# A change to a kernel

A Trainium2 kernel in raw Bass. Each change is traced through the code before it is run; then its result is given, and at the end why.

## The inputs

From the reference program:

~~~python
kernel_name = 'mk_seq_postln_d1_jaxref_r8_af30f6'
~~~

The reference program's inputs, by name, type and shape:

~~~text
L0_attn_x: float32 [2, 512, 256]
L0_attn_W_qkvz: float32 [256, 12288]
L0_attn_W_ba: float32 [256, 64]
L0_attn_conv_w: float32 [8192, 4]
L0_attn_dt_bias: float32 [32]
L0_attn_A_log: float32 [32]
L0_attn_norm_w: float32 [128]
L0_attn_W_out: float32 [4096, 256]
L0_ffn_Wr: float32 [256, 12]
L0_ffn_br: float32 [12]
L0_ffn_w1: float32 [12, 256, 640]
L0_ffn_b1: float32 [12, 640]
L0_ffn_w2: float32 [12, 640, 256]
L0_ffn_b2: float32 [12, 256]
L0_ffn_Wp1: float32 [256, 128]
L0_ffn_bp1: float32 [128]
L0_ffn_Wp2: float32 [128, 1]
L0_ffn_bp2: float32 [1]
~~~

## The kernel

This version passes the check below. Parts that the changes do not touch are left out, as marked.

~~~python
from contextlib import ExitStack
from dataclasses import dataclass
from typing import Callable
import concourse.bass as bass
from concourse import mybir
from concourse.alu_op_type import AluOpType as ALU
F32 = mybir.dt.float32
F16 = mybir.dt.float16
BF16 = mybir.dt.bfloat16
I32 = mybir.dt.int32
U32 = mybir.dt.uint32
ACT = mybir.ActivationFunctionType
AX = mybir.AxisListType.X
P = 128
B, S, H = 2, 512, 256
NK, NV, D = 16, 32, 128
R = NV // NK
HT = H // P
M = B * S // P
CH = S // P
U = M * R
TAPS = 4
# ... lines 23 to 26 left out
LNBETA, GAMMA, KAPPA, TOTAL, LOGG_HIGH, LOGG_LOW = range(GATES)
E, TOPK, I = 12, 3, 640
IT = I // P
HP = H // 2
PARTS = [(0, 0), (0, 1), (1, 0)]
SCALE = 64.0
# ... lines 33 to 95 left out
GATE_BANKS = (4, 2)
# ... lines 97 to 273 left out
def attention(nc, ins, y_tok, const, ones, ident16, zero, bank, sb, sem, experts):
# ... lines 275 to 297 left out
    Z = sb("Z", [P, U, P])
# ... lines 299 to 321 left out
    half = sb("half", [P, U])
# ... lines 323 to 330 left out
    xT = Z[:].rearrange("p u t -> p (u t)").rearrange("p (a t) -> p a t", a=HT)
# ... lines 332 to 336 left out
    ba_in, const_in, mask_in, gate_in, acc_in, wq_in, wz_in, wo_in = map(sem, (
        "ba_in", "const_in", "mask_in", "gate_in", "acc_in", "wq_in", "wz_in", "wo_in"))
    xT_in = [sem(f"xT_in{b}") for b in range(B)]
    x16_high, x16_low, made, gate_step = map(sem, ("x16_high", "x16_low", "made", "gate_step"))
    qkv_high, qkv_low, z_high, z_low, out_high, out_low = map(sem, (
        "qkv_high", "qkv_low", "z_high", "z_low", "out_high", "out_low"))
    tap_in = [sem(f"tap_in{par}") for par in range(2)]
    oT_in = [sem(f"oT_in{g}") for g in range(4)]
    full = {b: sem(f"bank{b}_full") for b in range(2, 8)}
    free = {b: sem(f"bank{b}_free") for b in range(2, 8)}
    proj_full, tap0_done, tap_done, silu_done, sq_done, rs_ready = map(sem, (
        "proj_full", "tap0_done", "tap_done", "silu_done", "sq_done", "rs_ready"))
    scaled, cleared = sem("scaled"), sem("cleared")
    zeroed, clear_rows = experts.zeroed, experts.clear_rows
    unit_ready = sem("unit_ready")
    ss_ready, rs_sum = sem("ss_ready"), sem("rs_sum")
    gc_ready, gl_ready, p_ready, aT_ready, aH_ready, aL_ready, res_high = map(sem, (
        "gc_ready", "gl_ready", "p_ready", "aT_ready", "aH_ready", "aL_ready", "res_high"))
    kd_ready, sq_out, sum_done, rso_ready, gated, oo_high, oo_low = map(sem, (
# ... lines 356 to 359 left out
        last = {}
# ... lines 361 to 395 left out
    def sync(sp):
# ... lines 397 to 421 left out
        def clear():
            sp.wait_ge(cleared, 1)
            for rows in clear_rows:
                sp.dma_start(rows, zero[:].unsqueeze(1).broadcast_to([P, rows.shape[1], P])).then_inc(zeroed, 16)
        xT_dram = ins["xT"].rearrange("(a p) t -> p a t", p=P)
        sp.dma_start(w_ba, ins["W_ba"].rearrange("(a p) n -> p a n", p=P)).then_inc(ba_in, 16)
        sp.dma_start(xT[:, :, columns(0)], xT_dram[:, :, columns(0)]).then_inc(xT_in[0], 16)
        load(0, 0, "qkv")
        sp.dma_start(xT[:, :, columns(1)], xT_dram[:, :, columns(1)]).then_inc(xT_in[1], 16)
# ... lines 431 to 455 left out
    def tensor(pe):
        mm, turn = nc.tensor.matmul, nc.tensor.transpose
# ... lines 458 to 464 left out
        def gate_rows(b):
            for m in range(b * CH, (b + 1) * CH):
                for a in range(HT):
                    last = mm(bank[:, GATE_BANKS[0], m * 64:(m + 1) * 64], xT[:, a, m * P:(m + 1) * P], w_ba[:, a, :],
                              start=(a == 0), stop=(a == HT - 1))
            return last
        def gate_rest():
            pe.wait_ge(xT_in[1], 16)
            gate_rows(1).then_inc(gate_step, 1)
# ... lines 474 to 542 left out
        def start(n, par, g):
            pe.wait_ge(aH_ready, 4 * n + g + 1)
            out = take(n, "st", g)
            for j in range(4):
                at = slice(j * P, (j + 1) * P)
# ... lines 548 to 582 left out
        def residual(n, par, g):
# ... lines 584 to 586 left out
            for j in range(4):
                u, at = 4 * g + j, slice(j * P, (j + 1) * P)
# ... lines 589 to 599 left out
        def finish_z(n, par, g):
            is_free(pe, n, ("res", g), ("once", g), taking=("Z", g))
            out = take(n, "Z", g)
            for j in range(4):
                u, at = 4 * g + j, slice(j * P, (j + 1) * P)
# ... lines 605 to 675 left out
    def scalar(act):
        do = nc.scalar.activation
        def high_x(b):
            act.wait_ge(xT_in[b], 16)
            do(x16[:, 0, :, b * S:(b + 1) * S], xT[:, :, b * S:(b + 1) * S], ACT.Copy).then_inc(x16_high, 1)
        def second_half():
            high_x(1)
        def gate_terms():
            act.wait_ge(gate_step, 5)
            do(gsc[:, 2:4], gsc[:, 2:4], ACT.Exp, scale=-1.0).then_inc(gate_step, 1)
# ... lines 686 to 688 left out
            do(gsc[:, 2:4], gsc[:, 2:4], ACT.Ln, bias=1.0).then_inc(gate_step, 1)
        def gate_powers():
            act.wait_ge(gate_step, 13)
            for which in (GAMMA, KAPPA, TOTAL):
                if which == KAPPA:
                    src = kappa_arg
                else:
                    src = bank[:, GATE_BANKS[which == GAMMA], 0:256].rearrange("p (n u) -> p n u", n=NK)
                do(gates[:, :, which].rearrange("p n m r -> p n (m r)"), src, ACT.Exp).then_inc(gate_step, 1)
        high_x(0)
        def split(n, par, which):
            if which == "qkv":
# ... lines 701 to 703 left out
                do(qkv16[:, 0], w_qkv[:], ACT.Copy, scale=SCALE).then_inc(qkv_high, 1)
            elif which == "z":
                act.wait_ge(wz_in, 16 * n + 16)
                is_full(act, n, ("z", 3, 1))
                do(z16[:, 0], w_z[:], ACT.Copy, scale=SCALE).then_inc(z_high, 1)
            else:
# ... lines 710 to 713 left out
                do(out16[:, 0], w_out[:], ACT.Copy, scale=normw[:, 0:1]).then_inc(out_high, 1)
# ... lines 715 to 730 left out
        def silu(n, par, t):
            i = TILES.index(t)
            act.wait_ge(tap_done, 12 * n + 3 * i + 3)
            if t:
                do(con[:, i % 2], con[:, i % 2], ACT.Silu, scale=1.0 / SCALE).then_inc(silu_done, 1)
# ... lines 736 to 764 left out
        def decays(n, par, g):
# ... lines 766 to 770 left out
            for j in range(4):
                m, r = 2 * g + j // 2, j % 2
                last = do(decay[:, g % 2, j // 2, r], at_bank("decay", g)[:, j * P:(j + 1) * P], ACT.Exp,
                          bias=gc[:, par, LNBETA, m, r:r + 1])
            freed(last, "decay", g)
        def high_part(n, par, g):
            act.wait_ge(unit_ready, 4 * n + g + 1)
            is_full(act, n, ("res", g, 1))
            do(aH[:, 4 * g:4 * g + 4], aT[:, g % 2], ACT.Copy).then_inc(aH_ready, 1)
# ... lines 780 to 782 left out
        def turn_level(n, par, lh):
# ... lines 784 to 786 left out
            src = at_bank("turn", lh).rearrange("p (q b) -> p q b", b=b)
# ... lines 788 to 790 left out
        def residual(n, par, g):
            is_full(act, n, ("res", g), ("Z", g, 1))
            do(res0[:, g], quads(at_bank("res", g)), ACT.Copy, scale=-1.0).then_inc(res_high, 1)
# ... lines 794 to 804 left out
        def qs(n, par, c):
# ... lines 806 to 808 left out
            for b in range(B):
                for r in range(R):
                    at = slice((b * R + r) * P, (b * R + r + 1) * P)
                    last = do(qss[:, c % 2, b, r], at_bank("qs", c)[:, at], ACT.Copy,
                              scale=gc[:, par, GAMMA, b * CH + c, r:r + 1])
            freed(last, "qs", c)
        def solve(n, par, c):
            is_full(act, n, ("solve", c), ("pdl", c - 1) if c else ("pdl", CH - 1, 1))
            freed(do(dl[:].rearrange("p b r d -> p (b r d)"), at_bank("solve", c), ACT.Copy,
                     scale=-1.0 if c else 1.0), "solve", c)
# ... lines 819 to 838 left out
        def weigh(n, par, g):
# ... lines 840 to 842 left out
            do(oo16[:, g, 0], oo[:, 4 * g:4 * g + 4], ACT.Copy).then_inc(oo_high, 1)
# ... lines 844 to 853 left out
    def vector(dve):
        tt, ts, stt = nc.vector.tensor_tensor, nc.vector.tensor_scalar, nc.vector.scalar_tensor_tensor
        nc.vector.memset(ones[:], 1.0).then_inc(made, 1)
        def low_x(b):
            dve.wait_ge(x16_high, b + 1)
            at = slice(b * S, (b + 1) * S)
            tt(x16[:, 1, :, at], xT[:, :, at], x16[:, 0, :, at], ALU.subtract).then_inc(x16_low, 1)
        def second_half():
# ... lines 862 to 870 left out
            ts(normw[:], normw[:], SCALE, None, ALU.mult).then_inc(scaled, 1)
        both = gsc.rearrange("p i m n r -> p (i m n r)")
        arg, soft = both[:, 0:512], both[:, 512:1024]
        def gate_terms():
# ... lines 875 to 878 left out
            ts(gsc[:, 0], rows[:, :, :, 0:R], -1.0, None, ALU.mult).then_inc(gate_step, 1)
            bias = dtA[:, 0].rearrange("p (n r) -> p n r", n=NK).unsqueeze(1).broadcast_to([P, M, NK, R])
            tt(gsc[:, 1], rows[:, :, :, R:2 * R], bias, ALU.add).then_inc(gate_step, 1)
            dve.wait_ge(gate_step, 4)
            stt(out=soft, in0=arg, scalar=-1.0, in1=arg, op0=ALU.mult, op1=ALU.max).then_inc(gate_step, 1)
            dve.wait_ge(gate_step, 8)
            stt(out=soft, in0=arg, scalar=0.0, in1=soft, op0=ALU.max, op1=ALU.add).then_inc(gate_step, 1)
            ts(dtA[:, 1], dtA[:, 1], -1.0, None, ALU.mult).then_inc(gate_step, 1)
# ... lines 887 to 892 left out
        def gate_args():
            dve.wait_ge(gate_step, 12)
            dve.wait_ge(made, 2)
            tt(kappa_arg, bank[:, GATE_BANKS[1], 256:512].rearrange("p (n u) -> p n u", n=NK),
               gates[:, :, LNBETA].rearrange("p n m r -> p n (m r)"), ALU.add).then_inc(gate_step, 1)
            logg16 = logg_half[:, 0:NK * U]
            nc.vector.tensor_copy(lower16[:], lower)
            ts(logg16, logg_all, -60000.0, None, ALU.max).then_inc(made, 1)
# ... lines 901 to 903 left out
            stt(out=gates[:, :, LOGG_LOW].rearrange("p n m r -> p n (m r)"),
                in0=logg_all.rearrange("p (n u) -> p n u", n=NK), scalar=-60000.0,
                in1=logg16.rearrange("p (n u) -> p n u", n=NK), op0=ALU.max, op1=ALU.subtract).then_inc(made, 1)
# ... lines 907 to 909 left out
        def split(n, par, which):
            if which == "qkv":
                dve.wait_ge(qkv_high, n + 1)
                stt(out=qkv16[:, 1], in0=w_qkv[:], scalar=SCALE, in1=qkv16[:, 0],
                    op0=ALU.mult, op1=ALU.subtract).then_inc(qkv_low, 1)
            elif which == "z":
                dve.wait_ge(z_high, n + 1)
                stt(out=z16[:, 1], in0=w_z[:], scalar=SCALE, in1=z16[:, 0],
                    op0=ALU.mult, op1=ALU.subtract).then_inc(z_low, 1)
            else:
# ... lines 920 to 922 left out
                stt(out=out16[:, 1], in0=w_out[:], scalar=normw[:, 0:1], in1=out16[:, 0],
                    op0=ALU.mult, op1=ALU.subtract).then_inc(out_low, 1)
        def tap(n, par, t):
            i = TILES.index(t)
            dve.wait_ge(tap0_done, 4 * n + i + 1)
            for k in range(1, TAPS):
# ... lines 929 to 931 left out
                stt(out=out, in0=bank[:, 0:B, 0:S - k], scalar=taps[:, par, t, TAPS - 1 - k:TAPS - k],
                    in1=out, op0=ALU.mult, op1=ALU.add).then_inc(tap_done, 1)
# ... lines 934 to 986 left out
        def ks(n, par, c):
            is_full(dve, n, ("ks", c))
            for b in range(B):
                for r in range(R):
                    m = b * CH + c
                    at = slice((b * R + r) * P, (b * R + r + 1) * P)
# ... lines 993 to 996 left out
        def su(n, par, c):
# ... lines 998 to 1000 left out
            else:
                is_full(dve, n, ("su", c), ("qs", c))
                for b in range(B):
                    for r in range(R):
                        at = slice((b * R + r) * P, (b * R + r + 1) * P)
# ... lines 1006 to 1018 left out
        def sum_squares(n, par, c):
# ... lines 1020 to 1022 left out
            nc.vector.tensor_reduce(sso[:].rearrange("p (b c r) -> p b c r", b=B, c=CH)[:, :, c], sqo[:, c % 2],
                                    AX, ALU.add).then_inc(sum_done, 1)
            if c == CH - 1:
                dve.wait_ge(sum_done, 5 * n + CH)
                s = sso[:].rearrange("p (m r) -> p m r", r=R)
                stt(out=s, in0=s, scalar=1.0 / P, in1=epsw[:, par].unsqueeze(2).broadcast_to([P, M, R]),
                    op0=ALU.mult, op1=ALU.add).then_inc(sum_done, 1)
# ... lines 1030 to 1055 left out
    def gpsimd(pool):
        tt = nc.gpsimd.tensor_tensor
        nc.gpsimd.memset(zero[:], 0.0).then_inc(cleared, 1)
        nc.gpsimd.memset(floor[:], P * EPS)
        nc.gpsimd.memset(half[:], -0.5).then_inc(rso_ready, 1)
        pool.wait_ge(rso_ready, 1)
        pool.wait_ge(const_in, 16)
        def norm(n, par, t):
            pool.wait_ge(ss_ready, n + 1)
            is_free(pool, n, ("tok", 0, 1), ("tok", 1, 1))
            tt(rs[:], ss[:], floor[:], ALU.add).then_inc(rs_sum, 1)
            pool.wait_ge(rs_sum, n + 1)
            tt(rs[:], rs[:], half[:, 0:M], ALU.pow).then_inc(rs_ready, 1)
# ... lines 1069 to 1076 left out
        def weights(n, par, g):
            is_free(pool, n, ("decay", g), ("kk", g))
            is_full(pool, n, ("pdl", 2 * (g % 2) + 1, 2))
            tt(pT[:, par, 4 * g:4 * g + 4].rearrange("p (m r) d -> p m r d", m=2),
               kkm[:, g % 2, :, 1].unsqueeze(2).broadcast_to([P, 2, R, P]), decay[:, g % 2], ALU.mult)\
                .then_inc(p_ready, 1)
# ... lines 1083 to 1087 left out
        def low_part(n, par, g):
            pool.wait_ge(aH_ready, 4 * n + g + 1)
            tt(aL[:, 4 * g:4 * g + 4], aT[:, g % 2], aH[:, 4 * g:4 * g + 4], ALU.subtract).then_inc(aL_ready, 1)
        def decayed_keys(n, par, c):
# ... lines 1092 to 1095 left out
            tt(kd[:, c % 2],
               k_tok[:, par].rearrange("p (b c) d -> p b c d", b=B)[:, :, c].unsqueeze(2)
               .broadcast_to([P, B, R, P]),
               gc[:, par, KAPPA].rearrange("p (b c) r -> p b c r", b=B)[:, :, c].unsqueeze(3)
               .broadcast_to([P, B, R, P]), ALU.mult).then_inc(kd_ready, 1)
        def low_outputs(n, par, g):
            pool.wait_ge(oo_high, 4 * n + g + 1)
            tt(oo16[:, g, 1], oo[:, 4 * g:4 * g + 4], oo16[:, g, 0], ALU.subtract).then_inc(oo_low, 1)
        def power(n, par, _):
# ... lines 1105 to 1107 left out
            tt(rso[:], sso[:], half[:], ALU.pow).then_inc(rso_ready, 1)
        run(pool, {"sq1": norm, "gl": decay_operand, "pT": weights, "unit": unit_part, "aL": low_part, "kd": decayed_keys,
                   "low": low_outputs, "power": power})
    return sync, tensor, scalar, vector, gpsimd
SPARSE = (TOPK * B * S + E * (P - 1)) // P
DYN = SPARSE - E
W = HT * I
IOTA, TOKEN = slice(0, P), slice(P, P + M)
ROW, SPARE = slice(P + M, P + M + 1), slice(P + M + 1, P + M + 2)
BOUND = slice(P + M + 2, P + 2 * M + 1)
# ... lines 1118 to 1127 stand in the diff
HIDDEN_BANK, PHI_BANK = 4, 5
@dataclass
class Experts:
    load_early: Callable
    load: Callable
    load_next: Callable
    load_late: Callable
    high: Callable
    low: Callable
# ... lines 1137 to 1144 left out
def feed_forward(nc, ins, y, const, ones, ident16, bank, out_dram, sb, sem):
    wts = sb("wts", [P, E, 2, 2, W], F16)
    spare_w = sb("spare_w", [P, 2 * W])
# ... lines 1148 to 1153 left out
    index = sb("index", [P, INDEX])
    b1p = sb("b1p", [P, E, IT])
    wr = sb("wr", [P, HT, E])
    br = sb("br", [P, E])
    before = sb("before", [P, E, E])
    b1e = sb("b1e", [E, I])
    b2 = sb("b2", [E, H])
    b2_16 = sb("b2_16", [E, 2, H], F16)
    wp2 = sb("wp2", [P, 1])
    bp1 = sb("bp1", [P, 1])
# ... lines 1164 to 1169 stand in the diff
    tile_f = sb("tile_f", [P, DYN])
    tile_i = sb("tile_i", [P, DYN], I32)
    gsh = sb("gsh", [P, SPARSE])
    sums = sb("sums", [P, 2, E])
    share = sb("share", [P, E])
    extra = sb("extra", [P, E])
    first_of = sb("first_of", [P, E])
    gidx = sb("gidx", [P, SPARSE], I32)
    sidx = sb("sidx", [P, SPARSE], I32)
    pooled = sb("pooled", [P, HT, B])
    pr1 = sb("pr1", [P, B])
    phi = sb("phi", [P, B])
    y_room = sb("y_room", [P, 2 * W])
    room = sb("room", [P, 2 * W])
    hot = sb("hot", [P, 4 * I])
    xg = sb("xg", [P, GB, 2 * H], F16)
    xT = sb("xT", [P, XB, 2 * HT, P], F16)
    osb = sb("osb", [P, OB, H])
# ... lines 1188 to 1195 left out
    sel16 = sb("sel16", [P, M, E], F16)
    slot_f = sb("slot_f", [P, TOPK, M])
    slot_i = sb("slot_i", [P, 3, TOPK, M], I32)
    low_k = sb("low_k", [P, TOPK, M])
    tile_k = sb("tile_k", [P, TOPK, M])
    hi_tile = sb("hi_tile", [E, DYN])
    gate16 = sb("gate16", [P, 2, M, E], F16)
    y16 = y_room[:, 0:M * H].bitcast(F16).rearrange("p (m c) -> p m c", m=M)
# ... lines 1204 to 1209 stand in the diff
    gated_b2 = y_room[:, 0:M * H].rearrange("p (m h) -> p m h", m=M)
    h32 = hot[:, 0:2 * I].rearrange("p (k i) -> p k i", k=2)
    h16 = hot[:, 2 * I:4 * I].bitcast(F16).rearrange("p (k w i) -> p k w i", k=2, w=2)
    low_hot = hot[:, 0:TOPK * M * P // 2].bitcast(F16).rearrange("p (k t) -> p k t", t=P)
    hi_hot = hot[:, TOPK * M * P // 2:TOPK * M * (P + SPARSE + 1) // 2].bitcast(F16)\
        .rearrange("p (k t) -> p k t", t=SPARSE + 1)[:, :, 0:SPARSE]
    ident, strict = const[:, 0], const[:, 1]
    y_dram = nc.dram_tensor("y_rows", (B * S, 2 * H), F16, kind="Internal").ap()
    sums_dram = [nc.dram_tensor(f"sum_rows{i}", (B * S + P, H), F32, kind="Internal").ap() for i in range(2)]
    clear_rows = [d.rearrange("(p k) (c h) -> p (k c) h", p=P, h=P) for d in sums_dram]
    zeroed = sem("zeroed")
    w_in = [sem(f"w_in{e}") for e in range(E)]
    wr_in, par_in, wp1_in, stored = map(sem, ("wr_in", "par_in", "wp1_in", "stored"))
    w_high, w_low = sem("w_high"), sem("w_low")
    norm_step, rstd_ready, y_ready, yT_full, yT_evac, y16_high, y16_low, y16_out = map(sem, (
        "norm_step", "rstd_ready", "y_ready", "yT_full", "yT_evac", "y16_high", "y16_low", "y16_out"))
    route, logits_full, chosen, placed, hot_low, hot_high, ids_full, slots = map(sem, (
        "route", "logits_full", "chosen", "placed", "hot_low", "hot_high", "ids_full", "slots"))
    chance, weight, weighed, shares_full, tile_known, bias_made = map(sem, (
        "chance", "weight", "weighed", "shares_full", "tile_known", "bias_made"))
    gate_parts, gT_full, gT_evac, b2_parts, b_full, b_evac, b1_full, b1_ready = map(sem, (
        "gate_parts", "gT_full", "gT_evac", "b2_parts", "b_full", "b_evac", "b1_full", "b1_ready"))
    gathered = [sem(f"gathered{i}") for i in range(GB)]
# ... lines 1233 to 1240 stand in the diff
    pool_full, pool_made, hidden_full, hidden_made, phi_full, phi_exp, phi_step, phi_made = map(sem, (
        "pool_full", "pool_made", "hidden_full", "hidden_made", "phi_full", "phi_exp", "phi_step", "phi_made"))
    def raw(e):
        if e >= E - 3:
            return (spare_w, y_room, room)[e - E + 3][:]
        return wts[:, e + 3].rearrange("p w k i -> p (w k i)").bitcast(F32)
    def norm_rows(dve, i, ms):
        for m in ms:
# ... lines 1249 to 1254 left out
        nc.vector.tensor_scalar(rstd[:, ms.start:ms.stop], mv[:, ms.start:ms.stop, 1], LN_EPS, None, ALU.add)\
            .then_inc(norm_step, 1)
    def norm_power(pool, i, ms):
        pool.wait_ge(norm_step, 4 * i + 4)
        at = slice(ms.start, ms.stop)
        nc.gpsimd.tensor_tensor(rstd[:, at], rstd[:, at], power[:, at], ALU.pow).then_inc(rstd_ready, 1)
    def norm_apply(dve, i, ms, done):
        dve.wait_ge(rstd_ready, i + 1)
        for m in ms:
            nc.vector.tensor_scalar(y[:, m], y[:, m], mv[:, m, 0:1], rstd[:, m:m + 1],
                                    ALU.subtract, ALU.mult).then_inc(done, 1)
    def rows_of(g):
        return range(2 * g, 2 * g + 2)
    def load_expert(eng, e):
        eng.dma_start(raw(e), ins["w"][e]).then_inc(w_in[e], 16)
# ... lines 1270 to 1272 left out
    def load(sp):
        sp.dma_start(wr[:], ins["Wr"].rearrange("(a p) e -> p a e", p=P)).then_inc(wr_in, 16)
        sp.dma_start(br[:], ins["br"].partition_broadcast(P)).then_inc(wr_in, 16)
        sp.dma_start(index[:], ins["index"]).then_inc(wr_in, 16)
        sp.dma_start(before[:], ins["before"].partition_broadcast(P)).then_inc(wr_in, 16)
        sp.dma_start(b1p[:], ins["b1p"]).then_inc(par_in, 16)
        sp.dma_start(b1e[:], ins["b1"]).then_inc(par_in, 16)
        sp.dma_start(b2[:], ins["b2"]).then_inc(par_in, 16)
        sp.dma_start(bp1[:], ins["bp1"].rearrange("(p a) -> p a", a=1)).then_inc(par_in, 16)
        sp.dma_start(bp2[:], ins["bp2"].partition_broadcast(P)).then_inc(par_in, 16)
        sp.dma_start(wp2[:], ins["Wp2"]).then_inc(par_in, 16)
    def load_next(act):
        for e in range(2, 5):
            load_expert(act, e)
# ... lines 1287 to 1301 stand in the diff
        norm_rows(dve, g, rows_of(g))
        if g:
            norm_apply(dve, g - 1, rows_of(g - 1), y_ready)
        if g == M // 2 - 1:
            norm_apply(dve, g, rows_of(g), y_ready)
            for k in range(4):
                dve.wait_ge(y16_high, k + 1)
                nc.vector.tensor_tensor(y16[:, 2 * k:2 * k + 2, H:2 * H], y[:, 2 * k:2 * k + 2],
                                        y16[:, 2 * k:2 * k + 2, 0:H], ALU.subtract).then_inc(y16_low, 1)
    def sync(sp):
# ... lines 1312 to 1321 left out
        for j in range(SPARSE):
            sp.wait_ge(gathered[j % GB], 16 * (j // GB) + 16)
            if j >= XB:
                sp.wait_ge(h_full, 2 * (j - XB + 1))
            sp.dma_start_transpose(out=xT[:, j % XB], in_=xg[:, j % GB]).then_inc(turned[j % XB], 16)
# ... lines 1327 to 1329 left out
        sp.wait_ge(added[0], 16 * ((SPARSE + 1) // 2))
        sp.wait_ge(added[1], 16 * (SPARSE // 2))
# ... lines 1332 to 1342 left out
    def tensor(pe):
        mm, turn = nc.tensor.matmul, nc.tensor.transpose
# ... lines 1345 to 1371 left out
        def tokens():
            for k in range(TOPK):
# ... lines 1374 to 1376 left out
                for m in range(M):
                    at = k * M + m
                    last = mm(bank[:, ID_BANK, 0:SPARSE], low_hot[:, at], hi_hot[:, at],
                              start=(at == 0), stop=(at == TOPK * M - 1))
# ... lines 1381 to 1385 left out
        def turn_gates(i):
            pe.wait_ge(gate_parts, 2)
            if i:
                pe.wait_ge(gT_evac, 1)
            for m in range(M):
                last = turn(bank[0:E, GATE_BANK].bitcast(F16)[:, m * P:(m + 1) * P], gate16[:, i, m, :], ident16[:])
            last.then_inc(gT_full, 1)
        def spread_biases():
            pe.wait_ge(tile_known, 2)
            pe.wait_ge(par_in, 96)
            pe.wait_ge(shares_full, 1)
            for t in range(IT):
                last = mm(bank[:, ROW_BANK, t * DYN:(t + 1) * DYN], b1e[:, t * P:(t + 1) * P], hi_tile[:], start=True, stop=True)
            last.then_inc(b1_full, 1)
        def biases(k):
            pe.wait_ge(gT_evac, 2)
            pe.wait_ge(b2_parts, 2)
            if k == 0:
                pe.wait_ge(b1_ready, 1)
            if k >= 2:
                pe.wait_ge(b_evac, k - 1)
            for j in range(2):
                m = 2 * k + j
                for i, (w, g) in enumerate(PARTS):
                    last = mm(bank[:, BIAS_BANKS[k % 2], j * H:(j + 1) * H], gT16[:, g, m * P:(m + 1) * P], b2_16[:, w],
                              start=(i == 0), stop=(i == len(PARTS) - 1))
            last.then_inc(b_full, 1)
        expert = {}
        def weights(j, which, w, at):
# ... lines 1415 to 1451 stand in the diff
            pe.wait_ge(joined, k + 1)
            for a in range(HT):
                for c in range(2 * half, 2 * half + 2):
                    last = mm(bank[:, POOL_BANKS[b][a], 0:1], facc[:, b * CH + c, a * P:(a + 1) * P],
                              ones[:, 0:1], start=(c == 0), stop=(c == CH - 1))
            if half:
                last.then_inc(pool_full, 1)
        def pool_hidden(b):
            pe.wait_ge(pool_made, b + 1)
            pe.wait_ge(wp1_in, 16)
            for a in range(HT):
                last = mm(bank[:, HIDDEN_BANK, b:b + 1], wp1[:, a], pooled[:, a, b:b + 1],
                          start=(a == 0), stop=(a == HT - 1))
# ... lines 1465 to 1470 left out
        turn_rows(1)
        logits(0)
        turn_rows(2)
        logits(1)
        turn_rows(3)
        logits(2)
        logits(3)
        places()
# ... lines 1479 to 1486 stand in the diff
            if j in extras:
                extras[j]()
        second(SPARSE - 1)
        for b in range(B):
            pool_rows(2 * b)
            pool_rows(2 * b + 1)
            pool_hidden(b)
            pool_phi(b)
    def scalar(act):
        do = nc.scalar.activation
        do(top[:, 0:1], ones[:, 0:1], ACT.Exp)
        weights = iter([(2, 1), (3, 0), (3, 1)])
        for g in range(4):
            act.wait_ge(y_ready, 2 * g + 2)
            do(y16[:, 2 * g:2 * g + 2, 0:H], y[:, 2 * g:2 * g + 2], ACT.Copy).then_inc(y16_high, 1)
            act.wait_ge(yT_full, g + 1)
            src = bank[:, TURN_BANKS[g % 2]].rearrange("p (a t) -> p a t", a=HT)
            do(yT[:, :, 2 * g * P:(2 * g + 2) * P], src, ACT.Copy).then_inc(yT_evac, 1)
            if g < 3:
                high(act, *next(weights))
# ... lines 1507 to 1509 left out
        act.wait_ge(par_in, 96)
        do(b2_16[:, 0], b2[:], ACT.Copy, scale=SCALE).then_inc(b2_parts, 1)
        act.wait_ge(weight, 1)
        do(ew[:], best[:, :, 0:TOPK], ACT.Exp).then_inc(weight, 1)
        high(act, 4, 0)
        high(act, 4, 1)
        high(act, 5, 0)
        def hidden(j):
            for half, ts in enumerate((PARTS_A, PARTS_B)):
# ... lines 1519 to 1532 stand in the diff
            if i == 0:
                low_done(act, E - 3, 1)
# ... lines 1535 to 1542 stand in the diff
                high(act, j + 6, 0)
        for b in range(B):
            act.wait_ge(hidden_full, b + 1)
            do(pr1[:, b:b + 1], bank[:, HIDDEN_BANK, b:b + 1], ACT.Relu, bias=bp1[:]).then_inc(hidden_made, 1)
            act.wait_ge(phi_full, b + 1)
            act.wait_ge(phi_step, 1)
            do(phi[:, b:b + 1], bank[:, PHI_BANK, b:b + 1], ACT.Exp, bias=bp2[:], scale=-1.0).then_inc(phi_exp, 1)
        act.wait_ge(means_made, 1)
        for m in range(CH):
            do(y[:, m], y[:, m], ACT.Identity, bias=means[:, m:m + 1]).then_inc(centred, 1)
        act.wait_ge(rstd_ready, 6)
        for m in range(CH):
            act.wait_ge(centred, m + 1)
            do(y[:, m], y[:, m], ACT.Copy, scale=rstd[:, m:m + 1]).then_inc(first_mixed, 1)
    def vector(dve):
        tt, ts, stt = nc.vector.tensor_tensor, nc.vector.tensor_scalar, nc.vector.scalar_tensor_tensor
        red = nc.vector.tensor_reduce
        copy = nc.vector.tensor_copy
        def per_expert(x):
            return x.unsqueeze(2).broadcast_to([P, M, E])
# ... lines 1563 to 1568 left out
        copy(strict16[:], strict).then_inc(consts_made, 1)
        copy(ones16[:], ones[:]).then_inc(consts_made, 1)
        copy(iota16[:], index[:, IOTA]).then_inc(consts_made, 1)
        dve.wait_ge(logits_full, 4)
        link(tt(logit[:], bank[:, LOGIT_BANK, 0:M * E].rearrange("p (m e) -> p m e", m=M),
                br[:].unsqueeze(1).broadcast_to([P, M, E]), ALU.add))
# ... lines 1575 to 1583 left out
        red(sel16[:], pick[:].rearrange("p k m e -> p m e k"), AX, ALU.max).then_inc(chosen, 1)
        tt(prob[:], logit[:], best[:, :, 0:1].broadcast_to([P, M, E]), ALU.subtract).then_inc(chance, 1)
        tt(ew[:], best[:, :, 0:TOPK], best[:, :, 0:1].broadcast_to([P, M, TOPK]), ALU.subtract).then_inc(chance, 1)
# ... lines 1587 to 1595 left out
        link(stt(out=sums[:, 0], in0=first_of[:], scalar=float(P), in1=index[:, EXTRA_SLOT], op0=ALU.mult, op1=ALU.add))
        dve.wait_ge(placed, 2)
        pos = bank[:, POS_BANK, 0:M * E].rearrange("p (m e) -> p m e", m=M)
        link(stt(out=weigh[:], in0=pos, scalar=float(P), in1=sums[:, 0].unsqueeze(1).broadcast_to([P, M, E]),
                 op0=ALU.is_ge, op1=ALU.mult))
        link(tt(weigh[:], weigh[:], pos, ALU.add))
        link(tt(weigh[:], weigh[:], index[:, FIRST_SLOT].unsqueeze(1).broadcast_to([P, M, E]), ALU.add))
        link(tt(prod[:], pick[:], weigh[:].unsqueeze(1).broadcast_to([P, TOPK, M, E]), ALU.mult))
        link(red(slot_f[:], prod[:], AX, ALU.add))
        link(copy(slot_i[:, 0], slot_f[:]))
        ts(slot_i[:, 1], slot_i[:, 0], 7, None, ALU.arith_shift_right)
        link(ts(slot_i[:, 2], slot_i[:, 0], P - 1, None, ALU.bitwise_and))
        copy(tile_k[:], slot_i[:, 1])
        link(copy(low_k[:], slot_i[:, 2]))
        for k in range(TOPK):
            for m in range(M):
                last = ts(hi_hot[:, k * M + m], iota16[:, 0:SPARSE], tile_k[:, k, m:m + 1], index[:, TOKEN][:, m:m + 1],
                          ALU.is_equal, ALU.mult)
        last.then_inc(hot_high, 1)
        for k in range(TOPK):
            for m in range(M):
                last = ts(low_hot[:, k * M + m], iota16[:], low_k[:, k, m:m + 1], None, ALU.is_equal)
            last.then_inc(hot_low, 1)
        dve.wait_ge(ids_full, 1)
        tokens = bank[:, ID_BANK, 0:SPARSE]
        ts(gidx[:], tokens, -1.0, 0.0, ALU.add, ALU.max).then_inc(slots, 1)
        link(ts(gsh[:], tokens, 0.0, index[:, SPARE], ALU.is_equal, ALU.mult))
        stt(out=sidx[:], in0=tokens, scalar=-1.0, in1=gsh[:], op0=ALU.add, op1=ALU.add).then_inc(slots, 1)
        dve.wait_ge(chance, 4)
        link(red(top[:], prob[:], AX, ALU.add))
        link(nc.vector.reciprocal(rtop[:], top[:]))
        link(tt(ew[:], ew[:], rtop[:].unsqueeze(2).broadcast_to([P, M, TOPK]), ALU.mult))
        tt(best[:, :, 0:TOPK], ew[:], ew[:, :, 0:1].broadcast_to([P, M, TOPK]), ALU.subtract).then_inc(weight, 1)
        low(dve, 1, 1)
        dve.wait_ge(weight, 2)
        link(red(rtop[:], ew[:], AX, ALU.add))
        link(nc.vector.reciprocal(rtop[:], rtop[:]))
# ... lines 1633 to 1638 stand in the diff
        link(red(sums[:, 0], bank[:, COUNT_BANK, 2 * P:2 * P + M * E].rearrange("p (m e) -> p e m", m=M), AX, ALU.add))
# ... lines 1640 to 1645 stand in the diff
            ends = prod[:].rearrange("p k m e -> p (k m e)")[:, 0:DYN * E].rearrange("p (j e) -> p j e", e=E)
            link(tt(ends, extra[:].unsqueeze(1).broadcast_to([P, DYN, E]),
                    index[:, IOTA][:, 0:DYN].unsqueeze(2).broadcast_to([P, DYN, E]), ALU.is_le))
            link(red(tile_f[:], ends, AX, ALU.add))
            link(ts(tile_f[:], tile_f[:], float(E - 1), None, ALU.min))
            copy(tile_i[:], tile_f[:]).then_inc(tile_known, 1)
            mine = pick[:].rearrange("p k m e -> p (k m e)")[:, 0:DYN * E].rearrange("p (j e) -> p j e", e=E)
            link(tt(mine, tile_f[:].unsqueeze(2).broadcast_to([P, DYN, E]),
                    index[:, IOTA][:, 0:E].unsqueeze(1).broadcast_to([P, DYN, E]), ALU.is_equal))
            link(tt(mine, mine, share[:].unsqueeze(1).broadcast_to([P, DYN, E]), ALU.mult))
            link(red(gsh[:, E:SPARSE], mine, AX, ALU.add))
# ... lines 1657 to 1663 stand in the diff
            ts(gate16[:, 0], weigh[:], SCALE, None, ALU.mult).then_inc(gate_parts, 1)
            dve.wait_ge(gate_parts, 1)
            stt(out=gate16[:, 1], in0=weigh[:], scalar=SCALE, in1=gate16[:, 0], op0=ALU.mult, op1=ALU.subtract)\
                .then_inc(gate_parts, 1)
            dve.wait_ge(b2_parts, 1)
# ... lines 1669 to 1698 stand in the diff
        todo = todo[2:]
        for j in range(SPARSE):
            hidden(j)
            if j:
                scaled_rows(j - 1)
            for x in todo[0:2]:
                low(dve, *x)
            todo = todo[2:]
            if j in extras:
                extras[j]()
        scaled_rows(SPARSE - 1)
        low_done(dve, E - 3, 1)
        dve.wait_ge(par_in, 96)
        tt(wp2w, ones[:], wp2[:].broadcast_to([P, P]), ALU.mult)
        ts(bp2[:], bp2[:], -1.0, None, ALU.mult).then_inc(phi_step, 1)
        def join(g):
            dve.wait_ge(back[g], 32)
            at = slice(2 * g, 2 * g + 2)
            link(tt(facc[:, at], facc[:, at], facc2[:, at], ALU.add))
            tt(facc[:, at], facc[:, at], gated_b2[:, at], ALU.add).then_inc(joined, 1)
# ... lines 1719 to 1725 stand in the diff
            dve.wait_ge(phi_exp, b + 1)
            ts(f, f, 1.0, None, ALU.add).then_inc(phi_step, 1)
            dve.wait_ge(phi_step, 3 * b + 2)
            nc.vector.reciprocal(f, f).then_inc(phi_step, 1)
# ... lines 1730 to 1736 stand in the diff
                stt(out=y[:, m], in0=facc[:, m], scalar=phi[:, m // CH:m // CH + 1], in1=y[:, m],
                    op0=ALU.mult, op1=ALU.add).then_inc(summed, 1)
            dve.wait_ge(summed, ms.stop)
        join(0)
        join(1)
        join(2)
        pool_mean(0)
        join(3)
# ... lines 1745 to 1750 left out
        ts(means[:], mv[:, 0:CH, 0], -1.0, None, ALU.mult).then_inc(means_made, 1)
# ... lines 1752 to 1758 left out
    def gpsimd(pool):
        nc.gpsimd.memset(power[:], -0.5).then_inc(power_made, 1)
        pool.wait_ge(power_made, 1)
        by_row = bass.IndirectOffsetOnAxis
        def gather(j):
            if j >= GB:
                pool.wait_ge(turned[(j - GB) % XB], 16 * ((j - GB) // XB) + 16)
            nc.gpsimd.indirect_dma_start(out=xg[:, j % GB], out_offset=None, in_=y_dram,
                                         in_offset=by_row(ap=gidx[:, j:j + 1].bitcast(U32), axis=0)).then_inc(gathered[j % GB], 16)
        def scatter(j):
            pool.wait_ge(o_evac, j + 1)
# ... lines 1770 to 1773 left out
            nc.gpsimd.indirect_dma_start(out=sums_dram[j % 2], out_offset=by_row(ap=sidx[:, j:j + 1].bitcast(U32), axis=0),
                                         in_=osb[:, j % OB], in_offset=None, compute_op=ALU.add).then_inc(added[j % 2], 16)
# ... lines 1776 to 1790 left out
def program(nc, ins, out):
    with ExitStack() as ctx:
# ... lines 1793 to 1797 left out
        bank = ctx.enter_context(nc.psum_tensor("bank", [P, 8, 512], F32))
        def sem(name):
# ... lines 1800 to 1802 left out
        with ExitStack() as stack:
            experts = feed_forward(nc, ins, y, const, ones, ident16, bank, out, buffers(stack), sem)
        with ExitStack() as stack:
            sync, tensor, scalar, vector, gpsimd = attention(nc, ins, y, const, ones, ident16, zero, bank, buffers(stack), sem, experts)
# ... lines 1807 to 1827 left out
def constants():
# ... lines 1829 to 1837 left out
    index = np.zeros((P, INDEX), np.float32)
# ... lines 1839 to 1846 left out
def kernel(**inputs):
# ... lines 1848 to 1855 left out
    tiles = [conv_w[0:NK * P].reshape(NK, 1, P, TAPS), conv_w[NK * P:2 * NK * P].reshape(NK, 1, P, TAPS),
# ... lines 1857 to 1876 left out
~~~

## The check

Each version is built for the chip and then run in the instruction-level simulator with its race detector on. The run must end, and the outputs must be finite and agree with the reference within bounds. A version can fail by a data race, a semaphore race, a deadlock, NaN or inf, wrong values, a read of memory that it has not written, or a refusal by the build. The simulator fills memory that was never written with NaN and refuses most reads of bytes that still belong to an earlier tile.

## Change 1, to the kernel above

~~~diff
--- before.py
+++ after.py
@@ -1118,10 +1118,11 @@
 FIRST_SLOT, EXTRA_SLOT = slice(P + 2 * M + 1, P + 2 * M + 1 + E), slice(P + 2 * M + 1 + E, P + 2 * M + 1 + 2 * E)
 INDEX = P + 2 * M + 1 + 2 * E
 GB, XB, OB = 4, 8, 4
-PARTS_A, PARTS_B = range(0, 3), range(3, IT)
+PARTS_A, PARTS_B = range(0, 2), range(2, IT)
 LOGIT_BANK, POS_BANK, COUNT_BANK, ID_BANK = 3, 5, 4, 6
 TURN_BANKS = (0, 1)
 H_BANKS = ((0, 1), (2, 3))
+WIDE_BANKS = (0, 3)
 O_BANKS = (6, 7)
 GATE_BANK, BIAS_BANKS, ROW_BANK = 5, (4, 5), 4
 POOL_BANKS = ((0, 1), (2, 3))
@@ -1164,6 +1165,7 @@
     bp2 = sb("bp2", [P, 1])
     strict16 = sb("strict16", [P, P], F16)
     ones16 = sb("ones16", [P, P], F16)
+    b1s = sb("b1s", [P, E, IT])
     b1d = sb("b1d", [P, IT, DYN])
     top = sb("top", [P, M])
     rtop = sb("rtop", [P, M])
@@ -1204,6 +1206,7 @@
     gT16 = spare_w[0:E, 0:B * S].bitcast(F16).rearrange("p (w t) -> p w t", w=2)
     wp1 = spare_w[:, B * S:B * S + HT * HP].rearrange("p (a e) -> p a e", a=HT)
     wp2w = spare_w[:, B * S + HT * HP:B * S + HT * HP + P]
+    rows2 = wts[:].rearrange("p e w k i -> p e w (k i)")
     yT = room[:, 0:HT * B * S].rearrange("p (a t) -> p a t", a=HT)
     facc = room[:, 0:M * H].rearrange("p (m h) -> p m h", m=M)
     facc2 = xT[:].rearrange("p k a t -> p (k a t)").bitcast(F32)[:, 0:M * H].rearrange("p (m h) -> p m h", m=M)
@@ -1233,8 +1236,8 @@
     turned = [sem(f"turned{i}") for i in range(XB)]
     added = [sem(f"added{i}") for i in range(2)]
     back = [sem(f"back{g}") for g in range(4)]
-    h_full, h_evac, h_high, h_low, o_full, o_evac = map(sem, (
-        "h_full", "h_evac", "h_high", "h_low", "o_full", "o_evac"))
+    h_full, h_evac, h_sum, h_high, h_low, o_full, o_evac = map(sem, (
+        "h_full", "h_evac", "h_sum", "h_high", "h_low", "o_full", "o_evac"))
     consts_made, power_made, share_made = map(sem, ("consts_made", "power_made", "share_made"))
     joined, summed, mixed, first_mixed, means_made, centred = map(sem, (
         "joined", "summed", "mixed", "first_mixed", "means_made", "centred"))
@@ -1287,15 +1290,21 @@
     def load_late(sp):
         for e in range(5, 7):
             load_expert(sp, e)
+    def part(e, w, low):
+        if w:
+            return wts[:, e, 1].rearrange("p w k -> p (w k)").rearrange("p (t w h) -> p t w h", t=IT, w=2)[:, :, low]
+        return wts[:, e, 0, low].rearrange("p (t h) -> p t h", t=IT)
+    def raw_part(e, w):
+        return raw(e)[:, w * W:(w + 1) * W].rearrange("p (t h) -> p t h", t=IT)
     def high(act, e, w):
         act.wait_ge(w_in[e], 16)
         if e >= 3:
             low_done(act, e - 3, w)
-        nc.scalar.activation(wts[:, e, w, 0], raw(e)[:, w * W:(w + 1) * W], ACT.Copy, scale=SCALE).then_inc(w_high, 1)
+        nc.scalar.activation(part(e, w, 0), raw_part(e, w), ACT.Copy, scale=SCALE).then_inc(w_high, 1)
     def low(dve, e, w):
         dve.wait_ge(w_high, 2 * e + w + 1)
-        nc.vector.scalar_tensor_tensor(out=wts[:, e, w, 1], in0=raw(e)[:, w * W:(w + 1) * W], scalar=SCALE,
-                                       in1=wts[:, e, w, 0], op0=ALU.mult, op1=ALU.subtract).then_inc(w_low, 1)
+        nc.vector.scalar_tensor_tensor(out=part(e, w, 1), in0=raw_part(e, w), scalar=SCALE,
+                                       in1=part(e, w, 0), op0=ALU.mult, op1=ALU.subtract).then_inc(w_low, 1)
     def low_done(eng, e, w):
         eng.wait_ge(w_low, 2 * e + w + 1)
     def normalise(dve, g):
@@ -1415,37 +1424,55 @@
             if j < E:
                 return wts[:, j, which, w, at]
             return wts[:, bass.ds(expert[j], 1), which, w, at].rearrange("p e i -> p (e i)")
+        def both_rows(j, at):
+            return rows2[:, bass.ds(expert[j], 1), 1, at].rearrange("p e i -> p (e i)")
         def first(j):
             if j < E:
                 low_done(pe, j, 0)
             if j == E:
                 pe.wait_ge(tile_known, 1)
+                pe.wait_ge(b1_ready, 1)
+            if j == E + 1:
+                pe.wait_ge(b_evac, 4)
             if j >= E:
                 expert[j] = pe.value_load(tile_i[0:1, j - E:j - E + 1], min_val=0, max_val=E - 1)
             pe.wait_ge(turned[j % XB], 16 * (j // XB) + 16)
+            if E <= j < E + 2:
+                pe.wait_ge(h_evac, 2 * j)
+            x = xT[:, j % XB].rearrange("p (x a) t -> p a x t", x=2)
             for half, ts in enumerate((PARTS_A, PARTS_B)):
                 if j >= 2:
-                    pe.wait_ge(h_evac, 2 * (j - 2) + half + 1)
-                out = bank[:, H_BANKS[j % 2][half]]
+                    pe.wait_ge(h_evac if j < E + 2 else h_sum, 2 * (j - 2) + half + 1 - (0 if j < E + 2 else 2 * E))
                 for i, t in enumerate(ts):
                     for a in range(HT):
-                        for k, (w, x) in enumerate(PARTS):
-                            last = mm(out[:, i * P:(i + 1) * P], weights(j, 0, w, slice(a * I + t * P, a * I + (t + 1) * P)),
-                                      xT[:, j % XB, x * HT + a], start=(a == k == 0),
-                                      stop=(a == HT - 1 and k == len(PARTS) - 1))
+                        at = slice(a * I + t * P, a * I + (t + 1) * P)
+                        if j < E:
+                            for k, (w, part) in enumerate(PARTS):
+                                last = mm(bank[:, H_BANKS[j % 2][half], i * P:(i + 1) * P], weights(j, 0, w, at), x[:, a, part],
+                                          start=(a == k == 0), stop=(a == HT - 1 and k == len(PARTS) - 1))
+                            continue
+                        both = bank[:, WIDE_BANKS[j % 2] + t // 2, 2 * P * (t % 2):2 * P * (t % 2 + 1)]
+                        mm(both, weights(j, 0, 0, at), x[:, a], start=(a == 0), stop=False)
+                        last = mm(both[:, 0:P], weights(j, 0, 1, at), x[:, a, 0], start=False, stop=(a == HT - 1))
                 last.then_inc(h_full, 1)
         def second(j):
             if j < E:
                 low_done(pe, j, 1)
             if j >= 2:
                 pe.wait_ge(o_evac, j - 1)
+            out = bank[:, O_BANKS[j % 2]]
             for t in range(IT):
                 if t in (0, PARTS_B[0]):
                     pe.wait_ge(h_low, 2 * j + (1 if t == 0 else 2))
-                for k, (h, w) in enumerate(PARTS):
-                    last = mm(bank[:, O_BANKS[j % 2], 0:H], h16[:, j % 2, h, t * P:(t + 1) * P],
-                              weights(j, 1, w, slice(t * H, (t + 1) * H)), start=(t == k == 0),
-                              stop=(t == IT - 1 and k == len(PARTS) - 1))
+                at = slice(2 * t * H, 2 * (t + 1) * H)
+                hi, lo = (h16[:, j % 2, k, t * P:(t + 1) * P] for k in range(2))
+                if j < E:
+                    mm(out[:, 0:H], hi, rows2[:, j, 1, at.start:at.start + H], start=(t == 0), stop=False)
+                    mm(out[:, 0:H], hi, rows2[:, j, 1, at.start + H:at.stop], start=False, stop=False)
+                    last = mm(out[:, 0:H], lo, rows2[:, j, 1, at.start:at.start + H], start=False, stop=(t == IT - 1))
+                    continue
+                mm(out, hi, both_rows(j, at), start=(t == 0), stop=False)
+                last = mm(out[:, 0:H], lo, both_rows(j, slice(at.start, at.start + H)), start=False, stop=(t == IT - 1))
             last.then_inc(o_full, 1)
         def pool_rows(k):
             b, half = divmod(k, 2)
@@ -1479,8 +1506,8 @@
         tokens()
         gate_sums()
         first(0)
-        extras = {6: spread_biases, 8: lambda: turn_gates(0), 9: lambda: turn_gates(1),
-                  **{11 + k: (lambda k=k: biases(k)) for k in range(4)}}
+        extras = {5: spread_biases, 7: lambda: turn_gates(0), 8: lambda: turn_gates(1),
+                  **{9 + k: (lambda k=k: biases(k)) for k in range(4)}}
         for j in range(1, SPARSE):
             first(j)
             second(j - 1)
@@ -1519,14 +1546,19 @@
                 act.wait_ge(h_full, 2 * j + half + 1)
                 if j == 0 and half == 0:
                     act.wait_ge(ids_full, 1)
+                    act.wait_ge(share_made, 2)
                 if j >= 2:
                     act.wait_ge(h_low, 2 * (j - 2) + half + 1)
                 if j == E:
                     act.wait_ge(b1_ready, 1)
+                    act.wait_ge(share_made, 3)
                 for i, t in enumerate(ts):
-                    bias = b1p[:, j, t:t + 1] if j < E else b1d[:, t, j - E:j - E + 1]
-                    last = do(h32[:, j % 2, t * P:(t + 1) * P], bank[:, H_BANKS[j % 2][half], i * P:(i + 1) * P], ACT.Relu,
-                              bias=bias, scale=1.0 / SCALE)
+                    if j < E:
+                        src, kind, bias = bank[:, H_BANKS[j % 2][half], i * P:(i + 1) * P], ACT.Relu, b1s[:, j, t:t + 1]
+                    else:
+                        src = bank[:, WIDE_BANKS[j % 2] + t // 2, 2 * P * (t % 2):2 * P * (t % 2) + P]
+                        kind, bias = ACT.Identity, b1d[:, t, j - E:j - E + 1]
+                    last = do(h32[:, j % 2, t * P:(t + 1) * P], src, kind, bias=bias, scale=gsh[:, j:j + 1])
                 last.then_inc(h_evac, 1)
         def gate_rows(i):
             act.wait_ge(gT_full, i + 1)
@@ -1535,8 +1567,8 @@
             do(gT16[:, i], bank[0:E, GATE_BANK].bitcast(F16), ACT.Copy).then_inc(gT_evac, 1)
         for j in range(SPARSE):
             hidden(j)
-            if j in (9, 10):
-                gate_rows(j - 9)
+            if j in (8, 9):
+                gate_rows(j - 8)
             if j + 5 < E:
                 high(act, j + 5, 1)
             if j + 6 < E:
@@ -1633,6 +1665,7 @@
         link(tt(ew[:], ew[:], rtop[:].unsqueeze(2).broadcast_to([P, M, TOPK]), ALU.mult))
         link(tt(prod[:], pick[:], ew[:].rearrange("p m k -> p k m").unsqueeze(3).broadcast_to([P, TOPK, M, E]), ALU.mult))
         red(weigh[:], prod[:].rearrange("p k m e -> p m e k"), AX, ALU.add).then_inc(weighed, 1)
+        dve.wait_ge(par_in, 96)
         low(dve, 2, 0)
         dve.wait_ge(shares_full, 1)
         dve.wait_ge(slots, 2)
@@ -1640,6 +1673,7 @@
         link(ts(sums[:, 1], counts, 1.0, None, ALU.max))
         link(nc.vector.reciprocal(sums[:, 1], sums[:, 1]))
         link(tt(share[:], sums[:, 0], sums[:, 1], ALU.mult))
+        tt(b1s[:], b1p[:], share[:].unsqueeze(2).broadcast_to([P, E, IT]), ALU.mult).then_inc(share_made, 1)
         ts(gsh[:, 0:E], share[:], 1.0 / SCALE, None, ALU.mult).then_inc(share_made, 1)
         def tiles():
             link(tt(extra[:], first_of[:], extra[:], ALU.add))
@@ -1657,7 +1691,9 @@
             ts(gsh[:, E:SPARSE], gsh[:, E:SPARSE], 1.0 / SCALE, None, ALU.mult).then_inc(share_made, 1)
         def spread():
             dve.wait_ge(tile_known, 1)
-            ts(hi_tile[:], tile_f[0:E], index[0:E, ROW], None, ALU.is_equal).then_inc(tile_known, 1)
+            dve.wait_ge(share_made, 3)
+            stt(out=hi_tile[:], in0=tile_f[0:E], scalar=index[0:E, ROW], in1=gsh[0:E, E:SPARSE], op0=ALU.is_equal, op1=ALU.mult)\
+                .then_inc(tile_known, 1)
         def gate_parts_of():
             dve.wait_ge(par_in, 96)
             link(tt(weigh[:], sel16[:], share[:].unsqueeze(1).broadcast_to([P, M, E]), ALU.mult))
@@ -1669,30 +1705,47 @@
             stt(out=b2_16[:, 1], in0=b2[:], scalar=SCALE, in1=b2_16[:, 0], op0=ALU.mult, op1=ALU.subtract).then_inc(b2_parts, 1)
         def biases_in():
             dve.wait_ge(b1_full, 1)
-            copy(b1d[:].rearrange("p t j -> p (t j)"), bank[:, ROW_BANK, 0:IT * DYN]).then_inc(b1_ready, 1)
+            ts(b1d[:].rearrange("p t j -> p (t j)"), bank[:, ROW_BANK, 0:IT * DYN], SCALE, None, ALU.mult).then_inc(b1_ready, 1)
         def bias_rows(k):
             dve.wait_ge(b_full, k + 1)
             ts(gated_b2[:, 2 * k:2 * k + 2].rearrange("p m h -> p (m h)"), bank[:, BIAS_BANKS[k % 2]],
-               1.0 / (SCALE * SCALE), None, ALU.mult).then_inc(b_evac, 1)
+               1.0 / SCALE, None, ALU.mult).then_inc(b_evac, 1)
         def hidden(j):
-            for half, (c, d) in enumerate(((0, 3 * P), (3 * P, I))):
+            for half, (c, d) in enumerate(((0, 2 * P), (2 * P, I))):
                 dve.wait_ge(h_evac, 2 * j + half + 1)
                 if half == 0 and j >= 2:
                     dve.wait_ge(o_full, j - 1)
-                copy(h16[:, j % 2, 0, c:d], h32[:, j % 2, c:d]).then_inc(h_high, 1)
-            for half, (c, d) in enumerate(((0, 3 * P), (3 * P, I))):
+                h = h32[:, j % 2, c:d]
+                if j < E:
+                    copy(h16[:, j % 2, 0, c:d], h).then_inc(h_high, 1)
+                    continue
+                b = WIDE_BANKS[j % 2]
+                rest = bank[:, b:b + 3].rearrange("p b c -> p (b c)").rearrange("p (t x c) -> p t x c", x=2, c=P)
+                stt(out=h.rearrange("p (t c) -> p t c", c=P), in0=rest[:, c // P:d // P, 1], scalar=gsh[:, j:j + 1],
+                    in1=h.rearrange("p (t c) -> p t c", c=P), op0=ALU.mult, op1=ALU.add).then_inc(h_sum, 1)
+            for half, (c, d) in enumerate(((0, 2 * P), (2 * P, I))):
+                h = h32[:, j % 2, c:d]
+                if j >= E:
+                    dve.wait_ge(h_sum, 2 * (j - E) + half + 1)
+                    ts(h16[:, j % 2, 0, c:d], h, 0.0, None, ALU.max).then_inc(h_high, 1)
+            for half, (c, d) in enumerate(((0, 2 * P), (2 * P, I))):
+                h = h32[:, j % 2, c:d]
                 dve.wait_ge(h_high, 2 * j + half + 1)
-                tt(h16[:, j % 2, 1, c:d], h32[:, j % 2, c:d], h16[:, j % 2, 0, c:d], ALU.subtract).then_inc(h_low, 1)
+                if j < E:
+                    tt(h16[:, j % 2, 1, c:d], h, h16[:, j % 2, 0, c:d], ALU.subtract).then_inc(h_low, 1)
+                else:
+                    stt(out=h16[:, j % 2, 1, c:d], in0=h, scalar=0.0, in1=h16[:, j % 2, 0, c:d], op0=ALU.max, op1=ALU.subtract)\
+                        .then_inc(h_low, 1)
         def scaled_rows(j):
             dve.wait_ge(o_full, j + 1)
             if j >= OB:
                 dve.wait_ge(added[j % 2], 16 * ((j - OB) // 2 + 1))
-            if j == 0:
-                dve.wait_ge(share_made, 1)
-            if j == E:
-                dve.wait_ge(share_made, 2)
-            ts(osb[:, j % OB], bank[:, O_BANKS[j % 2], 0:H], gsh[:, j:j + 1], None, ALU.mult).then_inc(o_evac, 1)
-        extras = {3: tiles, 4: spread, 6: gate_parts_of, 7: biases_in, **{12 + k: (lambda k=k: bias_rows(k)) for k in range(4)}}
+            out = bank[:, O_BANKS[j % 2]]
+            if j < E:
+                copy(osb[:, j % OB], out[:, 0:H]).then_inc(o_evac, 1)
+            else:
+                red(osb[:, j % OB], out.rearrange("p (w h) -> p h w", w=2), AX, ALU.add).then_inc(o_evac, 1)
+        extras = {2: tiles, 3: spread, 5: gate_parts_of, 6: biases_in, **{10 + k: (lambda k=k: bias_rows(k)) for k in range(4)}}
         todo = [(e, w) for e in range(2, E) for w in range(2)][1:]
         for x in todo[0:2]:
             low(dve, *x)
@@ -1719,7 +1772,7 @@
         def pool_mean(b):
             dve.wait_ge(pool_full, b + 1)
             for a in range(HT):
-                last = ts(pooled[:, a, b:b + 1], bank[:, POOL_BANKS[b][a], 0:1], 1.0 / S, None, ALU.mult)
+                last = ts(pooled[:, a, b:b + 1], bank[:, POOL_BANKS[b][a], 0:1], 1.0 / (S * SCALE), None, ALU.mult)
             last.then_inc(pool_made, 1)
         def early_exit(b):
             f = phi[:, b:b + 1]
@@ -1730,7 +1783,7 @@
             dve.wait_ge(phi_step, 3 * b + 3)
             ts(f, f, 0.7, -0.8, ALU.is_gt, ALU.mult).then_inc(phi_step, 1)
             dve.wait_ge(phi_step, 3 * b + 4)
-            ts(f, f, 1.0, None, ALU.add).then_inc(phi_made, 1)
+            ts(f, f, 1.0, 1.0 / SCALE, ALU.add, ALU.mult).then_inc(phi_made, 1)
             dve.wait_ge(phi_made, b + 1)
         def mix(ms):
             for m in ms:
~~~

### Trace

1. Inventory, in diff order.
- `PARTS_A, PARTS_B` become tiles 0-1 and 2-4. `WIDE_BANKS = (0, 3)` is new.
- New buffer `b1s` [P, 12, 5] and new view `rows2` of `wts`. New semaphore `h_sum`.
- `part`/`raw_part` interleave high and low halves of the second weights. `high` and `low` use them.
- PE `first`: new waits on `b1_ready`, `b_evac`, `h_evac`, `h_sum`, and wide matmuls into banks 0-2 or 3-5 for j >= E.
- PE `second`: matmuls of width 512 into `O_BANKS` for j >= E.
- PE extras move to `{5, 7, 8, 9..12}`.
- ACT `hidden`: `b1s`, `gsh` scale, Identity for j >= E, waits on `share_made`. `gate_rows` moves to j = 8, 9.
- DVE: `par_in` wait, `b1s` product, `hi_tile` weighted, `b1d` scaled, `bias_rows` factor, `hidden` split with `h_sum`, `scaled_rows` as copy or reduce, extras to `{2, 3, 5, 6, 10..13}`.
- DVE scale factors: `pool_mean` divides by `S * SCALE`; `early_exit` multiplies by `1.0 / SCALE`.

2. Constants. `E, TOPK, I = 12, 3, 640`, so IT = 5 and W = 1280. SPARSE = (3*1024 + 12*127)//128 = 4596//128 = 35, and DYN = 23. Hence E + 1 = 13, an odd tile, which takes banks 3, 4, 5.

3. Weight layout. `part(e, 1, low)` splits 2560 fp16 into 5 x 2 x 256, and `raw_part` is 5 x 256, so the shapes agree. Could a high write overwrite raw data still needed? `raw(e-3)` for w = 1 is fp32 1280..2559 of `wts[:, e]`, which is exactly `wts[:, e, 1]`, and `low_done(act, e - 3, w)` waits for its last reader. Closed. In `second`, `rows2[:, j, 1, 2tH : 2tH+H]` is the high part and the next 256 the low part, matching that layout.

4. Startup values. ACT `hidden(0)` waits `share_made` 2. DVE raises it with the `b1s` product and the `gsh[:, 0:E]` scaling, both ahead of its tile loop. They need `shares_full`, whose matmuls appear to belong to `gate_sums()`, called before `first(0)`; the body is left out. `b1p` arrives under `par_in`, and `dve.wait_ge(par_in, 96)` is ahead of the product. The third `share_made` comes from `tiles` at DVE j = 2; `spread` at j = 3 waits for 3. All increments come from DVE in order, so the count is unambiguous.

5. Wide banks on first use. `first(12)` writes banks 0-2. It waits `h_evac` 2*12 = 24, so ACT has evacuated tiles 0-11, which used banks 0-3. Each ACT half then reads after `h_full`; half 0 is bank 0 alone, half 1 is banks 1-2, and DVE follows ACT through `h_evac`. No bank is shared between engines without order there. DVE's `rest` slice takes tiles 0-1 and 2-4 out of 6, within three banks.

6. Banks 4 and 5. `first(13)` writes them, and they carry the bias rows (`BIAS_BANKS = (4, 5)`). The guard is
`if j == E + 1: pe.wait_ge(b_evac, 4)`.
Is the fourth increment able to arrive by then? The only printed increment of `b_evac` is in `bias_rows`, one per call, so all four calls must finish.

7. PE side of that question. The loop runs `first(j)`, `second(j - 1)`, then `extras[j]()`. Extras 9, 10, 11, 12 are `biases(0..3)`. `biases(0)` at j = 9 needs `gT_evac` 2: `turn_gates(1)` is at j = 8, and ACT's `gate_rows(1)` follows its `hidden(9)`, whose `h_full` 20 comes from `first(9)`. `biases(2)` at j = 11 needs `b_evac` 1, and `biases(3)` at j = 12 needs `b_evac` 2. So `b_full` 4 is reachable before `first(13)`.

8. DVE side. Its loop runs `hidden(j)`, `scaled_rows(j - 1)`, two `low` calls, then `extras[j]()`. With `**{10 + k: (lambda k=k: bias_rows(k)) for k in range(4)}`, the calls sit at:
- j = 10: `bias_rows(0)`, `b_evac` 1
- j = 11: `bias_rows(1)`, `b_evac` 2
- j = 12: `bias_rows(2)`, `b_evac` 3
- j = 13: `bias_rows(3)`, `b_evac` 4, after `hidden(13)`.

`biases(2)` and `biases(3)` are therefore served in time, by trips 10 and 11.

9. Trip 13 by hand. DVE `hidden(13)` starts with `dve.wait_ge(h_evac, 2 * j + half + 1)`, that is 27. ACT raises `h_evac` twice per tile, so 26 after tile 12. The 27th needs ACT `hidden(13)`, half 0, which waits `h_full` 2*13 + 1 = 27. PE raises `h_full` twice per `first`, so 26 after `first(12)`. The 27th comes from `first(13)`, which stands at `b_evac` 4, while the count is 3. The fourth increment lies behind `hidden(13)` on DVE. The Trainium skill (PSUM page) gives the VectorE queue as strict FIFO, so `bias_rows(3)` cannot pass the waiting `hidden(13)`.

10. Could another path break the circle? PE is itself stopped at that wait, so nothing later of PE runs. ACT is held by `h_full` 27 with `h_evac` at 26. `scaled_rows(12)` also stands after `hidden(13)`. Gathers and transposes on other queues do not touch `b_evac`. The circle is PE `first(13)` -> DVE `bias_rows(3)` -> DVE `hidden(13)` -> ACT `hidden(13)` -> PE `first(13)`. It has no dependence on timing.

11. Remaining places. Is `h_sum` indexed right? For j = 14, `first` waits 2*12 + half + 1 - 24 = half + 1, matching two increments per tile from j = 12. For j = 12 and 13 the `h_evac` form covers 2*(j-2)+half+1. Consistent.

Scale factors: `gsh` carries share/SCALE into the hidden rows, the second weights carry SCALE, and the sum keeps a factor SCALE that `pool_mean` and `early_exit` divide out. `bias_rows` dropping one SCALE agrees.

Wide operands: `x[:, a]` is [P, 2, 128] against an output of 256 columns, and `out` of 512 fp32 fills one bank, within the Trainium skill's limit on the PSUM page of one bank per matmul. The DVE reduce and `stt` take one PSUM input each, which that page allows.

12. Weighing. The riskiest shape is the 3-D moving operand, whose element counts match. Nothing printed races before tile 13. The circle of steps 8-10 is certain on every schedule: PE, ACT and DVE stop around tile 13 with `b_evac` at 3. The forecast is a deadlock.

Verdict before the run: it deadlocks (chance of passing: 3 in 100).

### Result

The version deadlocked.

~~~text
DeadlockException: Deadlock detected!
simulate(): machine quiescent with 5 timeline(s) still parked — deadlock:
  Core 0: PE waits for DVE, DVE waits for ACT, ACT waits for PE.
  Core 0: PE is stuck at I-15320 (TensorLoad, kernel.py:1438): b_evac (Sem146) is 3 and must be >= 4. DVE I-28153 (TensorScalarPtr, kernel.py:1711) would add 1, but comes 9 instructions after I-28137, where DVE is stuck.
  Core 0: DVE is stuck at I-28137 (EventSemaphore, just before kernel.py:1724): h_evac (Sem168) is 26 and must be >= 27. ACT I-23951 (Activation, kernel.py:1561) would add 1, but comes 2 instructions after I-23949, where ACT is stuck; 43 more instructions would add to it.
  Core 0: ACT is stuck at I-23949 (EventSemaphore, just before kernel.py:1561): h_full (Sem167) is 26 and must be >= 27. PE I-15386 (Matmult, kernel.py:1456) would add 1, but comes 19 instructions after I-15320, where PE is stuck; 43 more instructions would add to it.
  Core 0: SP is stuck at I-477 (EventSemaphore, just before kernel.py:1335): gathered0 (Sem149) is 80 and must be >= 96. PL I-30061 (DMACopy, kernel.py:1819) would add 16, but comes 4 instructions after I-30054, where PL is stuck; 3 more instructions would add to it.
  Core 0: PL is stuck at I-30054 (EventSemaphore, just before kernel.py:1827): o_evac (Sem173) is 12 and must be >= 13. DVE I-28151 (TensorReduce, kernel.py:1747) would add 1, but comes 8 instructions after I-28137, where DVE is stuck; 22 more instructions would add to it.
~~~

## Trying a fix

Step 9 found it: PE waits for `b_evac` 4 with 3, DVE for `h_evac` 27 with 26, ACT for `h_full` 27 with 26. `bias_rows(3)` must precede DVE's `hidden(13)`; starting the four calls at trip 9 supplies this and keeps the guard on banks 4 and 5.

~~~diff
--- before.py
+++ after.py
@@ -1746,5 +1746,5 @@
             else:
                 red(osb[:, j % OB], out.rearrange("p (w h) -> p h w", w=2), AX, ALU.add).then_inc(o_evac, 1)
-        extras = {2: tiles, 3: spread, 5: gate_parts_of, 6: biases_in, **{10 + k: (lambda k=k: bias_rows(k)) for k in range(4)}}
+        extras = {2: tiles, 3: spread, 5: gate_parts_of, 6: biases_in, **{9 + k: (lambda k=k: bias_rows(k)) for k in range(4)}}
         todo = [(e, w) for e in range(2, E) for w in range(2)][1:]
         for x in todo[0:2]:
~~~

On trip 9 + k, PE reaches `biases(k)` after `second(8 + k)`, which needs only DVE work ahead of `bias_rows(k)`. `b_evac` therefore reaches 4 on trip 12. The earlier write to `gated_b2` reuses `y_room`, but `low(10, 1)` and all other `low` calls end by trip 8. The main remaining risk is a fault in the wide tiles from 13 on, never run so far; their counts and banks agree in the printed lines. Chance of passing: 87 in 100.

The patched version passed the check.

The pass confirms that `b_evac` reaches 4 before PE's tile 13, and that tiles 13 to 34 run and agree; the patched version was not run on a chip. The patch cures the fault and keeps the wide banks and their guard. It gives up one trip of slack between `biases(k)` and `bias_rows(k)`. At j = 13, `pe.wait_ge(h_evac, 2 * j)` still orders more than bank 3 needs, since 24 already covers tile 11.

## Why change 1 failed

The deciding rule is the code's order plus the Trainium skill's strict FIFO for VectorE, stated on its PSUM page.

Before the change `bias_rows(3)` stood still later, at trip 15. That was safe because hidden tiles used only banks 0 to 3 and `first` had no `b_evac` wait, so no hidden tile waited for `bias_rows(3)`. On PE's queue, `biases(2)` and `biases(3)` at trips 13 and 14 waited only for `b_evac` 1 and 2, which DVE's trips 12 and 13 supplied. A chip would hang too (not run).

The trace in hindsight. The forecast of a deadlock was right, by the right cause. Steps 8 and 9 decided it, and step 10's remark that `scaled_rows(12)` is held too also holds. Step 4 rested on a left-out body, `gate_sums()`; the failing run got past trip 12, so `shares_full` was raised. The patched version keeps the wide banks, scale factors and `h_sum` indexing of steps 5 and 11, and its pass settles those for the simulator.

To carry over. When a new wait is put in front of one trip's work on an engine, find the trip in which the last needed increment is issued, and check that on its own FIFO queue it does not stand behind a wait fed, directly or through other engines, by that same work or by anything else behind the new wait on its queue.
